# A change to a kernel

A Trainium2 kernel in raw Bass. Each change is traced through the code before it is run; then its result is given, and at the end why.

## The inputs

From the reference program:

~~~python
kernel_name = 'mk_hybrid_d1_jaxref_r8_079c1e'
~~~

The reference program's inputs, by name, type and shape:

~~~text
L0_attn_a_x: float32 [16, 512, 128]
L0_attn_a_norm_w: float32 [128]
L0_attn_a_in_proj_w: float32 [512, 128]
L0_attn_a_conv_w: float32 [256, 4]
L0_attn_a_conv_b: float32 [256]
L0_attn_a_x_proj_w: float32 [40, 256]
L0_attn_a_dt_w: float32 [256, 8]
L0_attn_a_dt_b: float32 [256]
L0_attn_a_A_log: float32 [256, 16]
L0_attn_a_Dp: float32 [256]
L0_attn_a_out_proj_w: float32 [128, 256]
L0_attn_a_ff_w1: float32 [128, 128]
L0_attn_a_ff_b1: float32 [128]
L0_attn_a_ff_w2: float32 [128, 128]
L0_attn_a_ff_b2: float32 [128]
L0_attn_a_ff_ln_w: float32 [128]
L0_attn_a_ff_ln_b: float32 [128]
L0_attn_b_W_in: float32 [128, 128]
L0_attn_b_b_in: float32 [128]
L0_attn_b_B_mat: float32 [128, 16]
L0_attn_b_C_mat: float32 [16, 128]
L0_attn_b_W_B: float32 [128, 128]
L0_attn_b_b_B: float32 [128]
L0_attn_b_W_D: float32 [128, 128]
L0_attn_b_b_D: float32 [128]
L0_attn_b_W_out: float32 [128, 128]
L0_attn_b_b_out: float32 [128]
L0_attn_b_W_ig: float32 [128, 16]
L0_attn_b_b_ig: float32 [16]
L0_attn_b_W_fg: float32 [128, 16]
L0_attn_b_b_fg: float32 [16]
L0_attn_b_gamma: float32 [128]
L0_attn_b_beta: float32 [128]
L0_ffn_w_q: float32 [128, 1024]
L0_ffn_keys: float32 [8, 32, 2, 64]
L0_ffn_w_down: float32 [8192, 128]
L0_ffn_w_up: float32 [8192, 128]
~~~

## The kernel

This version passes the check below. Parts that the changes do not touch are left out, as marked.

~~~python
from contextlib import ExitStack
import concourse.bass as bass
from concourse import mybir
ALU = mybir.AluOpType
ACT = mybir.ActivationFunctionType
F32 = mybir.dt.float32
BF16 = mybir.dt.bfloat16
I32 = mybir.dt.int32
U32 = mybir.dt.uint32
AX_X = mybir.AxisListType.X
P = 128
NB, T = 16, 512
NT = T // P
DI = 256
NH = DI // P
NS = 16
NK = 4
DR = 8
HEADS, KEYS, DK = 8, 32, 64
GR = 2 * HEADS
SIM = GR * KEYS
EPS = 1e-5
EXP_AND_LN = "natural_log_exp_and_others"
GELU_AND_TANH = "gelu_and_others"
SILU = "silu_and_others"
SIGMOID = "sigmoid_and_others"
BC = 2 * NS
PART = (0, 64, 96)
DT0 = 32
IG, FG, BX = 0, 32, 64
NDA = 4
NBC = 3
NP = 4
NCR = 1
BUFFER = [n % NP for n in range(NS)]
HALF = NT // 2
SPREAD = [(0, 0)] + [x for n in range(NS) for x in ((0, n + 1), (1, n)) if x[1] < NS]
LEAD = 3
PRE, CORE, POST = "pre", "core", "post"
OFFSET = {PRE: 1, CORE: 0, POST: -1}
DEPTH = 4
LAST_ITERATION = NB - 1 + DEPTH
LOOP_FROM, LOOP_TO = 5, 15
TURN = 4 * NS
TAPS_SLOT = 5
SLOTS = {
# ... lines 47 to 52 left out
    "pe_out": (POST, (0,)),
    "pe_ff1": (POST, (0,)),
    "pe_ff2": (POST, (5,)),
    "pe_ln_a": (POST, (10,)),
    "pe_turn_e1": (POST, (24,)),
    "pe_sim_e1": (POST, (30, 35, 43, 45)),
    "pe_flip_e1": (POST, (40, 49)),
    "pe_code_e1": (POST, (40, 50)),
    "pe_sum_e1": (POST, (89, 97)),
    "pe_turn_b": (POST, (118,)),
    "pe_xp": (POST, (118,)),
    "pe_gate": (POST, (119,)),
    "pe_y": (POST, (125,)),
    "pe_z": (POST, (138,)),
    "pe_ln_c": (POST, (139,)),
    "pe_turn_e2": (POST, (174,)),
    "pe_sim_e2": (POST, (175, 177, 182, 183)),
    "pe_flip_e2": (POST, (179, 185)),
    "pe_code_e2": (POST, (181, 190)),
    "pe_sum_e2": (POST, (245, 247)),
    "act_rstd_x": (PRE, (0,)),
    "act_rms_x": (PRE, (3,)),
    "act_keep_x": (PRE, (37,)),
    "act_norm_x": (PRE, (8,)),
# ... lines 77 to 85 left out
    "act_out": (POST, (1,)),
    "act_gelu": (POST, (7,)),
    "act_rstd_a": (POST, (8,)),
    "act_rstd_e1": (POST, (18,)),
    "act_norm_e1": (POST, (23,)),
    "act_turn_e1": (POST, (25,)),
    "act_flip_e1": (POST, (43, 49)),
    "act_gelu_e1": (POST, (74, 78)),
    "act_scale_e1": (POST, (76, 85, 87, 92)),
    "act_out_e1": (POST, (92, 101)),
    "act_rstd_b": (POST, (109,)),
    "act_norm_b": (POST, (112,)),
    "act_turn_b": (POST, (123,)),
    "act_xp": (POST, (124,)),
    "act_gate": (POST, (126,)),
    "act_tanh": (POST, (138,)),
    "act_rstd_c": (POST, (139,)),
    "act_rstd_e2": (POST, (157,)),
    "act_norm_e2": (POST, (173,)),
    "act_turn_e2": (POST, (175,)),
    "act_flip_e2": (POST, (180, 190)),
    "act_gelu_e2": (POST, (230, 240)),
    "act_scale_e2": (POST, (243, 246, 246, 247)),
    "act_out_e2": (POST, (250, 252)),
    "dve_stats_x": (PRE, (0,)),
    "dve_square_x": (PRE, (5,)),
    "dve_shift_x": (PRE, (9,)),
# ... lines 113 to 129 left out
    "pool_delta": (PRE, (63,)),
    "pool_x1": (POST, (11,)),
    "pool_x3": (POST, (140,)),
    "pool_fetch_e1": (POST, (56, 58, 63, 66)),
    "pool_fetch_e2": (POST, (205, 222, 223, 234)),
    "sp_xres": (POST, (26,)),
    "sp_store": (POST, (220,)),
}
LAST_SLOTS = {
    "pe_out": (POST, (0,)),
    "pe_ff1": (POST, (0,)),
    "pe_ff2": (POST, (0,)),
    "pe_ln_a": (POST, (9,)),
    "pe_turn_e1": (POST, (22,)),
    "pe_sim_e1": (POST, (22, 25, 31, 36)),
    "pe_flip_e1": (POST, (25, 42)),
    "pe_code_e1": (POST, (26, 48)),
    "pe_sum_e1": (POST, (83, 90)),
    "pe_turn_b": (POST, (116,)),
    "pe_xp": (POST, (121,)),
    "pe_gate": (POST, (124,)),
    "pe_y": (POST, (124,)),
    "pe_z": (POST, (144,)),
    "pe_ln_c": (POST, (147,)),
    "pe_turn_e2": (POST, (173,)),
    "pe_sim_e2": (POST, (175, 179, 182, 186)),
    "pe_flip_e2": (POST, (179, 189)),
    "pe_code_e2": (POST, (181, 190)),
    "pe_sum_e2": (POST, (248, 254)),
    "act_out": (POST, (0,)),
    "act_gelu": (POST, (0,)),
    "act_rstd_a": (POST, (3,)),
    "act_rstd_e1": (POST, (11,)),
    "act_norm_e1": (POST, (23,)),
    "act_turn_e1": (POST, (23,)),
    "act_flip_e1": (POST, (33, 47)),
    "act_gelu_e1": (POST, (76, 79)),
    "act_scale_e1": (POST, (82, 86, 89, 96)),
    "act_out_e1": (POST, (97, 102)),
    "act_rstd_b": (POST, (111,)),
    "act_norm_b": (POST, (113,)),
    "act_turn_b": (POST, (122,)),
    "act_xp": (POST, (124,)),
    "act_gate": (POST, (125,)),
    "act_tanh": (POST, (128,)),
    "act_rstd_c": (POST, (144,)),
    "act_rstd_e2": (POST, (151,)),
    "act_norm_e2": (POST, (169,)),
    "act_turn_e2": (POST, (172,)),
    "act_flip_e2": (POST, (184, 189)),
    "act_gelu_e2": (POST, (218, 250)),
    "act_scale_e2": (POST, (230, 248, 251, 251)),
    "act_out_e2": (POST, (253, 255)),
    "dve_x1": (POST, (6,)),
    "dve_stats_e1": (POST, (10,)),
    "dve_shift_e1": (POST, (20,)),
# ... lines 186 to 204 left out
POOL_STATES = (1, 9, 11)
DVE_STATES = tuple(n for n in range(NS) if n not in POOL_STATES)
def offset(phase, slot):
    return OFFSET[phase] - slot // TURN
def due(stage, i, q, slot):
    phase, slots = SLOTS[stage]
    last = isinstance(i, int) and i >= NB and stage in LAST_SLOTS
    for k, own in enumerate(slots):
        new = LAST_SLOTS[stage][1][k] if last else own
        both = last and i == NB and new // TURN < own // TURN
        for x in (own, new) if both else (new,):
            o = offset(phase, x)
            assert -DEPTH <= o <= OFFSET[phase] and new // TURN <= own // TURN
            if x % TURN == slot and (not isinstance(i, int) or 0 <= i + o < NB):
                yield i + o, (q + o) % 2, k
def at(b, per, k=0):
    return b * per + (k + 1)
def later(b):
    return not (isinstance(b, int) and b == 0)
def second(b):
    return not (isinstance(b, int) and b < 2)
def phases(i):
    return {p for p, o in OFFSET.items() if p != POST and 0 <= i + o < NB}
def run_pipeline(eng, iteration):
    iteration(-1, 1, phases(-1))
    for i in range(LOOP_FROM):
        iteration(i, i % 2, phases(i))
    every = {PRE, CORE}
    with eng.Fori(LOOP_FROM, LOOP_TO - 1, 2) as i:
        iteration(i, LOOP_FROM % 2, every)
        iteration(i + 1, 1 - LOOP_FROM % 2, every)
    for i in range(LOOP_TO, LAST_ITERATION + 1):
        iteration(i, i % 2, phases(i))
def build(nc, A):
    with ExitStack() as ctx:
        def sb(name, shape, dt=F32):
            return ctx.enter_context(nc.sbuf_tensor(name, shape, dt))
        def sem(name):
            return ctx.enter_context(nc.semaphore(name))
# ... lines 244 to 262 left out
        ident16 = sb("ident16", [P, P], BF16)
# ... lines 264 to 306 left out
        class Experts:
            def __init__(self, n):
# ... lines 309 to 327 left out
                self.normed = sem(f"e{n}_normed")
                self.turned = sem(f"e{n}_turned")
                self.turned_sb = sem(f"e{n}_turned_sb")
                self.sim = sem(f"e{n}_sim")
                self.topped = sem(f"e{n}_topped")
                self.masked = sem(f"e{n}_masked")
                self.flipped = sem(f"e{n}_flipped")
                self.flipped_sb = sem(f"e{n}_flipped_sb")
                self.coded = sem(f"e{n}_coded")
                self.picks = sem(f"e{n}_picks")
                self.indexed = sem(f"e{n}_indexed")
                self.opened = sem(f"e{n}_opened")
                self.fetched = [sem(f"e{n}_fetched{t}") for t in range(NT)]
                self.dotted = sem(f"e{n}_dotted")
# ... lines 342 to 346 left out
        e1, e2 = Experts(1), Experts(2)
        bcast = [ctx.enter_context(nc.psum_tensor(f"bcast{k}", [P, 1, T], F32)) for k in range(NBC)]
        ysum = ctx.enter_context(nc.psum_tensor("ysum", [P, NH, T], F32))
        bank = [ctx.enter_context(nc.psum_tensor(f"bank{k}", [P, T], F32)) for k in range(3)]
# ... lines 351 to 442 left out
        def everywhere(row):
            return row.partition_broadcast(P)
# ... lines 445 to 464 left out
        FIRST = len(first_loads) + len(first_padded)
        LOADS = len(loads)
        with nc.Block() as setup:
            @setup.sync
            def _(sp):
                sp.dma_start(x_in[:], A["x"][0]).then_inc(x_loaded, 16)
                for dst, src in first_loads[1::2]:
                    sp.dma_start(dst, src).then_inc(first_in, 16)
                sp.wait_ge(cleared, 1)
                for dst, src in first_padded[1::2]:
                    sp.dma_start(dst, src).then_inc(first_in, 16)
            @setup.gpsimd
            def _(pool):
                pool.memset(ident[:], 0.0).then_inc(made, 1)
                pool.wait_ge(made, 1)
                pool.affine_select(out=ident[:], in_=ident[:], compare_op=ALU.not_equal, fill=1.0, base=0,
                                   pattern=[[-1, P]], channel_multiplier=1).then_inc(made, 1)
                pool.iota(powers_i, pattern=[[2 * KEYS, P // KEYS]], base=127 + 2 * KEYS - 2,
                          channel_multiplier=-2).then_inc(made, 1)
                pool.wait_ge(made, 3)
                pool.tensor_scalar(out=powers_i, in0=powers_i, scalar1=0.0, scalar2=254.0, op0=ALU.max,
                                   op1=ALU.min).then_inc(made, 1)
                pool.wait_ge(made, 4)
                pool.tensor_scalar(out=powers_i, in0=powers_i, scalar1=float(1 << 23), scalar2=None,
                                   op0=ALU.mult).then_inc(made, 1)
                pool.wait_ge(made, 5)
                pool.affine_select(out=powers_f, in_=powers_f, compare_op=ALU.is_ge, fill=0.0, base=0,
                                   pattern=[[-KEYS, P // KEYS]], channel_multiplier=1).then_inc(made, 1)
                pool.wait_ge(made, 6)
                pool.affine_select(out=powers_f, in_=powers_f, compare_op=ALU.is_ge, fill=0.0, base=KEYS - 1,
                                   pattern=[[KEYS, P // KEYS]], channel_multiplier=-1).then_inc(made, 1)
            @setup.vector
            def _(dve):
                for tile in (w_xproj, w_dt, w_gate, w_c):
                    nc.vector.memset(tile[:], 0.0)
                nc.vector.memset(b_gate[:], 0.0).then_inc(cleared, 1)
                for tile in (xrT, split[0], split[1], dbl, gates):
                    nc.vector.memset(tile[:], 0.0)
                nc.vector.memset(dA[:, :, :, 0:1], 0.0)
                nc.vector.memset(eps[:], EPS)
                dve.wait_ge(made, 7)
                nc.vector.tensor_copy(powers[:], powers_f)
                nc.vector.tensor_copy(ident16[:], ident[:])
                nc.vector.tensor_scalar(minus[:], ident[:], -1.0, None, ALU.mult)
                dve.wait_ge(cleared, 1)
                nc.vector.tensor_tensor(pick[:], ident[:, 0:BC], ident[:, PART[1]:PART[1] + BC],
                                        ALU.add).then_inc(cleared, 1)
                dve.wait_ge(cleared, 2)
                nc.vector.tensor_tensor(pick[:], pick[:], ident[:, PART[2]:PART[2] + BC], ALU.add)
            @setup.scalar
            def _(act):
                for dst, src in first_loads[0::2]:
                    act.dma_start(dst, src).then_inc(first_in, 16)
                act.wait_ge(cleared, 1)
                for dst, src in first_padded[0::2]:
                    act.dma_start(dst, src).then_inc(first_in, 16)
        def multiplied(c, n):
            if n in POOL_STATES:
                return pool_read, at(c, len(POOL_STATES), POOL_STATES.index(n))
            return read_out, at(c, len(DVE_STATES), DVE_STATES.index(n))
        def spread_used(c, k):
            w, n = SPREAD[k]
            if w == 0:
                return fed, at(c, NS, n)
            if n in POOL_STATES:
                return c_kept, at(c, len(POOL_STATES), POOL_STATES.index(n))
            return multiplied(c, n)
        block = ctx.enter_context(nc.Block())
        @block.sync
        def _(sp):
            def iteration(i, q, has):
                if isinstance(i, int) and i == -1:
                    for dst, src in loads:
                        sp.dma_start(dst, src).then_inc(weights_in, 16)
                b = {p: i + o for p, o in OFFSET.items()}
                if PRE in has:
                    n = b[PRE]
                    if later(n):
                        sp.wait_ge(p_normed, at(n - 1, 1))
                        sp.wait_ge(p_kept, at(n - 1, 1))
                    if later(n):
                        sp.dma_start(x_in[:], A["x"][n]).then_inc(x_loaded, 16)
                for slot in range(TURN):
                    for m, r, _ in due("sp_xres", i, q, slot):
                        if later(m):
                            sp.wait_ge(x1_done, at(m - 1, 1))
                        sp.dma_start(x_res[:].rearrange("p (a d) -> p a d", a=NT),
                                     A["x"][m]).then_inc(xres_loaded, 16)
                    for m, r, _ in due("sp_store", i, q, slot):
                        sp.wait_ge(e2.added, at(m, 2, 1))
                        sp.dma_start(A["y"][m], x3[r][:]).then_inc(stored, 16)
            run_pipeline(sp, iteration)
            sp.wait_ge(stored, 16 * NB)
        @block.tensor
        def _(pe):
            busy, half_done = {}, set()
            def claim(k, i):
                assert k not in half_done
                if k in busy:
                    s, per, nth, off = busy[k]
                    pe.wait_ge(s, at(i + off, per, nth))
            def fill(k, i, m, stage, step, s, per, nth=0):
                phase, slots = SLOTS[stage]
                busy[k] = (s, per, nth, m - i if isinstance(i, int) else offset(phase, slots[step]))
            def turn(k, src, s):
                for t in range(NT):
                    mm = nc.tensor.transpose(bank[k][:, t * P:(t + 1) * P], src[:, t, :], ident[:])
                mm.then_inc(s, 1)
            def token_major(k, src, weight, rest_of, centring, s):
                for t in range(NT):
                    tok = slice(t * P, (t + 1) * P)
                    nc.tensor.matmul(bank[k][:, tok], src[:, tok], weight[:], start=True, stop=False,
                                     skip_group_check=True)
                    mm = nc.tensor.matmul(bank[k][:, tok], rest_of[:, tok], centring[:], start=False,
                                          stop=True, skip_group_check=True)
                mm.then_inc(s, 1)
            def experts_sim(e, k, i, m, stage, t):
                claim(k, i)
                if t == 0:
                    pe.wait_ge(e.turned_sb, at(m, 1))
                nc.tensor.matmul(bank[k][:], e.xnT[:, t * P:(t + 1) * P], w_sim[:], start=True,
                                 stop=True).then_inc(e.sim, 1)
                fill(k, i, m, stage, t, e.masked, NT, t)
            def experts_flip(e, k, i, m, stage, half):
                claim(k, i)
                pe.wait_ge(e.masked, at(m, NT, (half + 1) * HALF - 1))
                flat = bank[k][:].bitcast(BF16)
                for t in range(HALF):
                    for c in range(SIM // P):
                        mm = nc.tensor.transpose(flat[:, t * SIM + c * P:t * SIM + (c + 1) * P],
                                                 e.mask[:, t, c * P:(c + 1) * P], ident16[:])
                mm.then_inc(e.flipped, 1)
                fill(k, i, m, stage, half, e.flipped_sb, 2, half)
            def experts_code(e, k, i, m, stage, half):
                claim(k, i)
                pe.wait_ge(e.flipped_sb, at(m, 2, half))
                for t in range(HALF):
                    for c in range(SIM // P):
                        at_g = t * GR + c * (P // KEYS)
                        mm = nc.tensor.matmul(bank[k][:, at_g:at_g + P // KEYS], e.flip[:, t, c * P:(c + 1) * P],
                                              powers[:], start=True, stop=True, skip_group_check=True)
                mm.then_inc(e.coded, 1)
                fill(k, i, m, stage, half, e.indexed, 2, half)
            def experts_sum(e, k, i, m, stage, half, residual):
                tiles = slice(half * HALF, (half + 1) * HALF)
                total = bank[k][:].rearrange("p (t d) -> p t d", t=NT)[:, tiles, :]
# ... lines 611 to 615 left out
                nc.tensor.matmul(total, ident[:], residual[:, tiles, :], start=True, stop=False,
                                 skip_group_check=True)
                pe.wait_ge(e.scaled, at(m, NT, (half + 1) * HALF - 1))
                for h in range(HEADS):
                    mm = nc.tensor.matmul(total, ident[:], e.rows[:, tiles, h, P:2 * P], start=False,
                                          stop=(h == HEADS - 1), skip_group_check=True)
                mm.then_inc(e.summed, 1)
                if half == 1:
                    half_done.remove(k)
# ... lines 625 to 638 left out
            def iteration(i, q, has):
# ... lines 640 to 645 left out
                def spread(c, part, k):
                    w, n = SPREAD[k]
                    if k == 0:
                        pe.wait_ge(split_done, at(c, 1))
                    if k >= NBC:
                        pe.wait_ge(*spread_used(c, k - NBC))
                    elif later(c):
                        pe.wait_ge(*spread_used(c - 1, max(x for x in range(2 * NS) if x % NBC == k)))
                    r = w * NS + n
                    nc.tensor.matmul(bcast[k % NBC][:, 0, :], pick[:, r:r + 1].to_broadcast([P, P]), part[:],
                                     start=True, stop=True).then_inc((b_spread, c_spread)[w], 1)
                for slot in range(TURN):
# ... lines 658 to 660 left out
                    if CORE in has and part == 0:
# ... lines 662 to 666 left out
                        for k in [n - 1] * (n > 0) + [n] * (n == NS - 1):
                            pe.wait_ge(*multiplied(c, k))
                            for j in range(NH):
                                mm = nc.tensor.matmul(ysum[:, j, :], ident[:], hp[:, BUFFER[k], j, :],
                                                      start=(k == 0), stop=(k == NS - 1))
                            mm.then_inc(y_sum, 1)
                    for m, r, _ in due("pe_skip", i, q, slot):
                        pe.wait_ge(skip_scaled, at(m, 1))
                        for j in range(NH):
                            nc.tensor.matmul(ysum[:, j, :], ident[:], ucs[r][:, j, :], start=False, stop=False)
                    for m, r, k in due("pe_sim_e2", i, q, slot):
                        experts_sim(e2, 0, i, m, "pe_sim_e2", k)
                    for m, r, k in due("pe_flip_e2", i, q, slot):
                        experts_flip(e2, 0, i, m, "pe_flip_e2", k)
                    for m, r, k in due("pe_code_e2", i, q, slot):
                        experts_code(e2, 0, i, m, "pe_code_e2", k)
                    for m, r, _ in due("pe_turn_x", i, q, slot):
                        claim(0, i)
                        pe.wait_ge(p_normed, at(m, 1))
                        turn(0, xr, p_turned)
                        fill(0, i, m, "pe_turn_x", 0, p_turned_sb, 1)
                    for m, r, k in due("pe_conv", i, q, slot):
# ... lines 689 to 696 left out
                        else:
                            mm = nc.tensor.matmul(bank[0][:], w_res[:, (k - NH) * P:(k - NH + 1) * P],
                                                  xrT[:, NK - 1:NK - 1 + T], start=True, stop=True)
                        mm.then_inc(conv_mm, 1)
                        fill(0, i, m, "pe_conv", k, conv_sb, 2 * NH, k)
                    for m, r, _ in due("pe_xproj", i, q, slot):
                        claim(0, i)
                        pe.wait_ge(silu_done, at(m, 1))
                        for j in range(NH):
                            mm = nc.tensor.matmul(bank[0][:], w_xproj[:, j, :], ucs[r][:, j, :],
                                                  start=(j == 0), stop=(j == NH - 1))
                        mm.then_inc(dbl_mm, 1)
                        fill(0, i, m, "pe_xproj", 0, dbl_sb, 1)
                    for m, r, k in due("pe_rest", i, q, slot):
# ... lines 711 to 721 left out
                    for m, r, _ in due("pe_turn_e2", i, q, slot):
                        claim(0, i)
                        pe.wait_ge(e2.normed, at(m, 1))
                        turn(0, e2.xn, e2.turned)
                        fill(0, i, m, "pe_turn_e2", 0, e2.turned_sb, 1)
# ... lines 727 to 731 left out
                    for m, r, _ in due("pe_out", i, q, slot):
# ... lines 733 to 738 left out
                        for t in range(NT):
                            mm = nc.tensor.matmul(bank[1][:, t * P:(t + 1) * P], xn0[r][:, t, :], ident[:],
                                                  start=False, stop=True, skip_group_check=True)
                        mm.then_inc(a_out, 1)
                        fill(1, i, m, "pe_out", 0, a_out_sb, 1)
                    for m, r, _ in due("pe_ff1", i, q, slot):
                        claim(1, i)
                        pe.wait_ge(a_out_sb, at(m, 1))
                        nc.tensor.matmul(bank[1][:], w_ff1[:], outT[:], start=True, stop=True).then_inc(a_h1, 1)
                        fill(1, i, m, "pe_ff1", 0, a_h1_sb, 1)
                    for m, r, _ in due("pe_ff2", i, q, slot):
# ... lines 750 to 758 left out
                        claim(1, i)
                        pe.wait_ge(e1.normed, at(m, 1))
                        turn(1, e1.xn, e1.turned)
                        fill(1, i, m, "pe_turn_e1", 0, e1.turned_sb, 1)
                    for m, r, k in due("pe_sim_e1", i, q, slot):
                        experts_sim(e1, 1, i, m, "pe_sim_e1", k)
                    for m, r, k in due("pe_flip_e1", i, q, slot):
                        experts_flip(e1, 1, i, m, "pe_flip_e1", k)
                    for m, r, k in due("pe_code_e1", i, q, slot):
                        experts_code(e1, 1, i, m, "pe_code_e1", k)
                    for m, r, _ in due("pe_z", i, q, slot):
                        claim(2, i)
                        pe.wait_ge(b_y_sb, at(m, 1))
                        token_major(2, xnbT, w_y, xpT, centre, b_z)
# ... lines 773 to 784 left out
                    for m, r, _ in due("pe_xp", i, q, slot):
                        claim(2, i)
                        pe.wait_ge(b_turned_sb, at(m, 1))
                        nc.tensor.matmul(bank[2][:], w_xp[:], xnbT[:], start=True, stop=True).then_inc(b_xp_mm, 1)
                        fill(2, i, m, "pe_xp", 0, b_xp_sb, 1)
                    for m, r, _ in due("pe_gate", i, q, slot):
                        claim(2, i)
                        pe.wait_ge(b_xp_sb, at(m, 1))
                        nc.tensor.matmul(bank[2][:], w_gate[:], xpT[:], start=True, stop=True).then_inc(b_gate_mm, 1)
                        fill(2, i, m, "pe_gate", 0, b_fed, 1)
                    for m, r, _ in due("pe_y", i, q, slot):
                        claim(2, i)
                        nc.tensor.matmul(bank[2][:], w_d[:], xpT[:], start=True, stop=False)
                        pe.wait_ge(b_scanned, at(m, 1))
                        nc.tensor.matmul(bank[2][:], w_c[:], gates[:], start=False, stop=True).then_inc(b_y_mm, 1)
                        fill(2, i, m, "pe_y", 0, b_y_sb, 1)
                    for m, r, k in due("pe_sum_e2", i, q, slot):
# ... lines 802 to 804 left out
        def _(act):
            table = [None]
            def needs(name):
                if table[0] != name:
                    act.preload_act_table_set(name)
                    table[0] = name
            def inverse_root(var, ln, out, logged, ln_at, done, scale=1.0):
                nc.scalar.activation(ln[:], var, ACT.Ln, bias=eps[:, 0:1], scale=scale).then_inc(logged, 1)
                act.wait_ge(logged, ln_at)
                nc.scalar.activation(out[:], ln[:], ACT.Exp, scale=-0.5).then_inc(done, 1)
            def normalise(dst, src, scale, offset, s):
                for t in range(NT):
                    op = nc.scalar.activation(dst[:, t, :], src[:, t, :], ACT.Identity, scale=scale[:, t:t + 1],
                                              bias=offset[:, t:t + 1])
                op.then_inc(s, 1)
            def tokens(k):
                return bank[k][:].rearrange("p (t d) -> p t d", t=NT)
            def squared(k, out, total, s, m):
                if later(m):
                    act.wait_ge(s, at(m - 1, 1))
                for t in range(NT):
                    op = nc.scalar.activation(out[:, t, :], tokens(k)[:, t, :], ACT.Square,
                                              accum_out=total[:, t:t + 1])
                op.then_inc(s, 1)
                act.wait_ge(s, at(m, 1))
            def experts_rstd(e, m):
                needs(EXP_AND_LN)
                act.wait_ge(e.stats, at(m, 2, 1))
                inverse_root(e.mv[:, :, 1], e.ln, e.rs, e.logged, at(m, 1), e.rstd)
            def experts_norm(e, rows, m):
                act.wait_ge(e.shifted, at(m, 1))
                if later(m):
                    act.wait_ge(e.turned, at(m - 1, 1))
                    act.wait_ge(e.dotted, at(m - 1, NT, NT - 1))
                normalise(e.xn, rows, e.rs, e.off, e.normed)
            def experts_turned(e, k, m):
                act.wait_ge(e.turned, at(m, 1))
                nc.scalar.activation(e.xnT[:], bank[k][:], ACT.Copy).then_inc(e.turned_sb, 1)
            def experts_flip(e, k, m, half):
                act.wait_ge(e.flipped, at(m, 2, half))
                if half == 1:
                    act.wait_ge(e.coded, at(m, 2, 0))
                elif later(m):
                    act.wait_ge(e.coded, at(m - 1, 2, 1))
                nc.scalar.activation(e.flip[:].rearrange("p t g -> p (t g)"), bank[k][:].bitcast(BF16),
                                     ACT.Copy).then_inc(e.flipped_sb, 1)
            def experts_gelu(e, m, half):
                tiles = slice(half * HALF, (half + 1) * HALF)
                needs(GELU_AND_TANH)
                act.wait_ge(e.dotted, at(m, NT, (half + 1) * HALF - 1))
                nc.scalar.activation(e.act[:, tiles, :], e.dot[:, tiles, :], ACT.Gelu).then_inc(e.gelu, 1)
            def experts_out(e, k, dst, m, half):
                tiles = slice(half * HALF, (half + 1) * HALF)
                act.wait_ge(e.summed, at(m, 2, half))
                nc.scalar.activation(dst[:, tiles, :], tokens(k)[:, tiles, :], ACT.Copy).then_inc(e.added, 1)
            def experts_scale(e, m, t):
                if t % HALF == 0:
                    act.wait_ge(e.weighed, at(m, 2, t // HALF))
                for h in range(HEADS):
                    row = e.rows[:, t, h, P:2 * P]
                    op = nc.scalar.activation(row, row, ACT.Copy, scale=e.coef[:, t, h:h + 1])
                op.then_inc(e.scaled, 1)
            def iteration(i, q, has):
# ... lines 868 to 884 left out
                for slot in range(TURN):
                    n, part = divmod(slot, TURN // NS)
                    if CORE in has and part == 0:
                        for k in range(LEAD + 1) if n == 0 else [n + LEAD] if n + LEAD < NS else []:
                            decays_of(k)
                        if n in POOL_STATES:
# ... lines 891 to 896 left out
                            nc.scalar.activation(c_row[:, k % NCR, :], bcast[SPREAD.index((1, n)) % NBC][:, 0, :],
                                                 ACT.Copy).then_inc(c_kept, 1)
                    for m, r, _ in due("act_rstd_x", i, q, slot):
                        needs(EXP_AND_LN)
# ... lines 901 to 916 left out
                        nc.scalar.activation(outT[:], bank[1][:], ACT.Identity,
                                             bias=b_ff2[:, 0:1]).then_inc(a_out_sb, 1)
                    for m, r, _ in due("act_tanh", i, q, slot):
                        needs(GELU_AND_TANH)
                        act.wait_ge(b_y_mm, at(m, 1))
                        nc.scalar.activation(xnbT[:], bank[2][:], ACT.Tanh, bias=b_d[:, 0:1]).then_inc(b_y_sb, 1)
                    for m, r, k in due("act_flip_e1", i, q, slot):
                        experts_flip(e1, 1, m, k)
                    for m, r, k in due("act_gelu_e1", i, q, slot):
                        experts_gelu(e1, m, k)
                    for m, r, _ in due("act_gelu", i, q, slot):
                        needs(GELU_AND_TANH)
                        act.wait_ge(a_h1, at(m, 1))
                        nc.scalar.activation(h1T[:], bank[1][:], ACT.Gelu, bias=b_ff1[:, 0:1]).then_inc(a_h1_sb, 1)
# ... lines 931 to 966 left out
                    for m, r, _ in due("act_turn_x", i, q, slot):
                        act.wait_ge(p_turned, at(m, 1))
                        nc.scalar.activation(xrT[:, NK - 1:NK - 1 + T], bank[0][:], ACT.Copy).then_inc(p_turned_sb, 1)
                    for m, r, k in due("act_conv", i, q, slot):
                        act.wait_ge(conv_mm, at(m, 2 * NH, k))
# ... lines 972 to 983 left out
                    for m, r, _ in due("act_dbl", i, q, slot):
                        act.wait_ge(dbl_mm, at(m, 1))
                        nc.scalar.activation(dbl[:], bank[0][:], ACT.Copy)
                        nc.scalar.activation(split[r][:], bank[0][:], ACT.Copy).then_inc(dbl_sb, 1)
                    for m, r, k in due("act_split", i, q, slot):
                        act.wait_ge(rest_mm, at(m, 2, k))
                        nc.scalar.activation(split[r][PART[k + 1]:, :], bank[0][PART[k + 1]:, :],
                                             ACT.Copy).then_inc((part2, split_done)[k], 1)
                    for m, r, k in due("act_soft", i, q, slot):
                        act.wait_ge(dt_mm, at(m, NH, k))
# ... lines 994 to 1021 left out
                    for m, r, _ in due("act_turn_b", i, q, slot):
                        act.wait_ge(b_turned, at(m, 1))
                        nc.scalar.activation(xnbT[:], bank[2][:], ACT.Copy).then_inc(b_turned_sb, 1)
                    for m, r, _ in due("act_xp", i, q, slot):
                        act.wait_ge(b_xp_mm, at(m, 1))
# ... lines 1027 to 1033 left out
                    for m, r, _ in due("act_rstd_e2", i, q, slot):
                        experts_rstd(e2, m)
                    for m, r, _ in due("act_norm_e2", i, q, slot):
                        experts_norm(e2, x3[r], m)
                    for m, r, _ in due("act_turn_e2", i, q, slot):
                        experts_turned(e2, 0, m)
                    for m, r, k in due("act_flip_e2", i, q, slot):
                        experts_flip(e2, 0, m, k)
                    for m, r, k in due("act_gelu_e2", i, q, slot):
                        experts_gelu(e2, m, k)
                    for m, r, t in due("act_scale_e2", i, q, slot):
                        experts_scale(e2, m, t)
                    for m, r, k in due("act_out_e2", i, q, slot):
                        experts_out(e2, 1, x3[r], m, k)
# ... lines 1048 to 1050 left out
        def _(dve):
            def statistics(src, st, mv, s, base):
                for t in range(NT):
                    op = nc.vector.bn_stats(st[:, t, :], src[:, t, :])
                op.then_inc(s, 1)
                dve.wait_ge(s, base)
                nc.vector.memset(idle_dve[:], 0.0)
                for t in range(NT):
                    op = nc.vector.bn_aggr(mv[:, t, :], st[:, t, :])
                op.then_inc(s, 1)
            def tokens(k):
                return bank[k][:].rearrange("p (t d) -> p t d", t=NT)
            def negative_mean(out, mv, scale, s):
                nc.vector.scalar_tensor_tensor(out=out[:], in0=mv[:, :, 0], scalar=-1.0, in1=scale[:],
                                               op0=ALU.mult, op1=ALU.mult).then_inc(s, 1)
            def residual(dst, k, scale, rest_of, s):
                for t in range(NT):
                    op = nc.vector.scalar_tensor_tensor(out=dst[:, t, :], in0=tokens(k)[:, t, :],
                                                        scalar=scale[:, t:t + 1], in1=rest_of[:, t, :],
                                                        op0=ALU.mult, op1=ALU.add)
                op.then_inc(s, 1)
            def experts_top(e, k, n, t):
                half, place = divmod(t, HALF)
                dve.wait_ge(e.sim, at(n, NT, t))
                sims = bank[k][:].rearrange("p (g k) -> p g k", g=GR)
                nc.vector.tensor_reduce(e.top[:, t, :], sims, AX_X, ALU.max).then_inc(e.topped, 1)
                if half == 1:
                    dve.wait_ge(e.flipped, at(n, 2, 0))
                elif later(n):
                    dve.wait_ge(e.flipped, at(n - 1, 2, 1))
                dve.wait_ge(e.topped, at(n, NT, t))
                nc.vector.tensor_tensor(e.mask[:, place, :].rearrange("p (g k) -> p g k", g=GR), sims,
                                        e.top[:, t, :].unsqueeze(2).to_broadcast([P, GR, KEYS]),
                                        ALU.is_equal).then_inc(e.masked, 1)
            def experts_index(e, k, n, half):
                tiles = slice(half * HALF, (half + 1) * HALF)
                codes = bank[k][:].bitcast(I32)[:, 0:HALF * GR].rearrange("p (t g) -> p t g", t=HALF)
                dve.wait_ge(e.coded, at(n, 2, half))
                nc.vector.tensor_scalar(e.bits[:, tiles, :], codes, 23, None,
                                        ALU.logical_shift_right).then_inc(e.picks, 1)
# ... lines 1091 to 1100 left out
            def experts_dot(e, n, t):
                dve.wait_ge(e.fetched[t], (n + 1) * (16 * HEADS))
                for h in range(HEADS):
                    row = e.rows[:, t, h, 0:P]
                    op = nc.vector.tensor_tensor_reduce(row, row, e.xn[:, t, :], 1.0, 0.0, ALU.mult, ALU.add,
                                                        e.dot[:, t, h:h + 1])
                op.then_inc(e.dotted, 1)
            def experts_weigh(e, n, half):
                tiles = slice(half * HALF, (half + 1) * HALF)
                dve.wait_ge(e.gelu, at(n, 2, half))
                nc.vector.scalar_tensor_tensor(out=e.coef[:, tiles, :], in0=e.score[:, tiles, :], scalar=0.0,
                                               in1=e.act[:, tiles, :], op0=ALU.max,
                                               op1=ALU.mult).then_inc(e.weighed, 1)
            def scale_taps():
                dve.wait_ge(first_in, 16 * FIRST)
                nc.vector.tensor_scalar(in_t, in_t, norm_w[:, 0:1], None, ALU.mult).then_inc(tapped, 1)
                dve.wait_ge(tapped, 1)
                nc.vector.tensor_copy(w_res[:], in_t[:, DI:2 * DI])
                for k in range(NK):
                    op = nc.vector.tensor_tensor(w_taps[:, k, :], in_t[:, 0:DI], taps[:, k, :], ALU.mult)
                op.then_inc(tapped, 1)
# ... lines 1122 to 1149 left out
                def spread_tile(w, n):
                    return bcast[SPREAD.index((w, n)) % NBC][:].to_broadcast([P, NH, T])
                def feed(c, src, n):
                    if n == 0:
                        dve.wait_ge(du_done, at(c, 1))
                    dve.wait_ge(b_spread, at(c, NS, n))
                    before = [k for k in range(n) if BUFFER[k] == BUFFER[n]]
                    if before:
                        dve.wait_ge(y_sum, at(c, NS, before[-1]))
                    elif later(c):
                        dve.wait_ge(y_sum, at(c - 1, NS, max(k for k in range(NS) if BUFFER[k] == BUFFER[n])))
                    nc.vector.tensor_tensor(hp[:, BUFFER[n], :, :], src[:], spread_tile(0, n),
                                            ALU.mult).then_inc(fed, 1)
# ... lines 1163 to 1264 left out
        def _(pool):
            def fetch(e, n, t):
                if t % HALF == 0:
                    pool.wait_ge(e.indexed, at(n, 2, t // HALF))
                    if later(n):
                        pool.wait_ge(e.summed, at(n - 1, 2, t // HALF))
                    pool.sem_inc(e.opened, 1)
                for h in range(HEADS):
                    pool.indirect_dma_start(
                        e.rows[:, t, h, :], None, A["experts"],
                        bass.IndirectOffsetOnAxis(ap=e.index[:, t, h:h + 1], axis=0)).then_inc(e.fetched[t], 16)
            def iteration(i, q, has):
                if isinstance(i, int) and i == 0:
                    pool.wait_ge(cleared, 8)
                b = {p: i + o for p, o in OFFSET.items()}
                for slot in range(TURN):
                    n, part = divmod(slot, TURN // NS)
                    if CORE in has and part == 0 and n in POOL_STATES:
                        c, k = b[CORE], POOL_STATES.index(n)
                        pool.wait_ge(scanned, at(c, NS, n))
                        pool.wait_ge(c_kept, at(c, len(POOL_STATES), k))
                        state = hp[:, BUFFER[n], :, :]
                        pool.tensor_tensor(state, state,
                                           c_row[:, k % NCR, :].unsqueeze(1).to_broadcast([P, NH, T]),
                                           ALU.mult).then_inc(pool_read, 1)
                    for m, r, _ in due("pool_x1", i, q, slot):
                        rows = x_res[:].rearrange("p (t d) -> p t d", t=NT)
                        pool.wait_ge(xres_loaded, (m + 1) * 16)
                        pool.tensor_tensor(rows, rows, ln_b[:].unsqueeze(1).to_broadcast([P, NT, P]),
                                           ALU.add).then_inc(a_shift, 1)
                    for m, r, _ in due("pool_x3", i, q, slot):
                        pool.wait_ge(e1.added, at(m, 2, 1))
                        pool.wait_ge(b_turned, at(m, 1))
                        pool.tensor_tensor(xnb[:], x2[:], beta[:].unsqueeze(1).to_broadcast([P, NT, P]),
                                           ALU.add).then_inc(c_shift, 1)
                    for m, r, _ in due("pool_delta", i, q, slot):
                        pool.wait_ge(dt_log, at(m, 1))
                        pool.tensor_tensor(delta[r][:], delta[r][:], du[r][:], ALU.add).then_inc(delta_done, 1)
                        pool.wait_ge(delta_done, at(m, 1))
                        if second(m):
                            pool.wait_ge(fed, at(m - 2, NS, NS - 1))
                        pool.tensor_tensor(du[r][:], delta[r][:], ucs[r][:, 0:NH, :], ALU.mult).then_inc(du_done, 1)
                    for m, r, t in due("pool_fetch_e2", i, q, slot):
                        fetch(e2, m, t)
                    for m, r, t in due("pool_fetch_e1", i, q, slot):
                        fetch(e1, m, t)
            run_pipeline(pool, iteration)
def kernel(**inputs):
# ... lines 1313 to 1315 left out
    def a(name):
        return np.asarray(inputs["L0_attn_a_" + name])
    def b(name):
        return np.asarray(inputs["L0_attn_b_" + name])
    def f(name):
        return np.asarray(inputs["L0_ffn_" + name])
    def halves(v):
        return v.reshape(NH, P, -1).transpose(1, 0, 2)
# ... lines 1324 to 1349 left out
    tensors = {k: nc.dram_tensor("in_" + k, v.shape, mybir.dt.from_np(v.dtype), kind="ExternalInput").ap()
               for k, v in data.items()}
    tensors["x"] = tensors["x"].rearrange("b (t p) d -> b p t d", p=P)
    y = nc.dram_tensor("y", (NB, T, P), F32, kind="ExternalOutput").ap()
# ... lines 1354 to 1357 left out
~~~

## The check

Each version is built for the chip and then run in the instruction-level simulator with its race detector on. The run must end, and the outputs must be finite and agree with the reference within bounds. A version can fail by a data race, a semaphore race, a deadlock, NaN or inf, wrong values, a read of memory that it has not written, or a refusal by the build. The simulator fills memory that was never written with NaN and refuses most reads of bytes that still belong to an earlier tile.

## Change 1, to the kernel above

~~~diff
--- before.py
+++ after.py
@@ -34,6 +34,7 @@
 NCR = 1
 BUFFER = [n % NP for n in range(NS)]
 HALF = NT // 2
+FLIPS = 16 * HALF * (SIM // P)
 SPREAD = [(0, 0)] + [x for n in range(NS) for x in ((0, n + 1), (1, n)) if x[1] < NS]
 LEAD = 3
 PRE, CORE, POST = "pre", "core", "post"
@@ -56,7 +57,6 @@
     "pe_ln_a": (POST, (10,)),
     "pe_turn_e1": (POST, (24,)),
     "pe_sim_e1": (POST, (30, 35, 43, 45)),
-    "pe_flip_e1": (POST, (40, 49)),
     "pe_code_e1": (POST, (40, 50)),
     "pe_sum_e1": (POST, (89, 97)),
     "pe_turn_b": (POST, (118,)),
@@ -67,7 +67,6 @@
     "pe_ln_c": (POST, (139,)),
     "pe_turn_e2": (POST, (174,)),
     "pe_sim_e2": (POST, (175, 177, 182, 183)),
-    "pe_flip_e2": (POST, (179, 185)),
     "pe_code_e2": (POST, (181, 190)),
     "pe_sum_e2": (POST, (245, 247)),
     "act_rstd_x": (PRE, (0,)),
@@ -89,7 +88,7 @@
     "act_rstd_e1": (POST, (18,)),
     "act_norm_e1": (POST, (23,)),
     "act_turn_e1": (POST, (25,)),
-    "act_flip_e1": (POST, (43, 49)),
+    "sp_flip_e1": (POST, (43, 49)),
     "act_gelu_e1": (POST, (74, 78)),
     "act_scale_e1": (POST, (76, 85, 87, 92)),
     "act_out_e1": (POST, (92, 101)),
@@ -103,7 +102,7 @@
     "act_rstd_e2": (POST, (157,)),
     "act_norm_e2": (POST, (173,)),
     "act_turn_e2": (POST, (175,)),
-    "act_flip_e2": (POST, (180, 190)),
+    "sp_flip_e2": (POST, (180, 190)),
     "act_gelu_e2": (POST, (230, 240)),
     "act_scale_e2": (POST, (243, 246, 246, 247)),
     "act_out_e2": (POST, (250, 252)),
@@ -133,7 +132,7 @@
     "pool_fetch_e1": (POST, (56, 58, 63, 66)),
     "pool_fetch_e2": (POST, (205, 222, 223, 234)),
     "sp_xres": (POST, (26,)),
-    "sp_store": (POST, (220,)),
+    "sp_store": (POST, (255,)),
 }
 LAST_SLOTS = {
     "pe_out": (POST, (0,)),
@@ -142,7 +141,6 @@
     "pe_ln_a": (POST, (9,)),
     "pe_turn_e1": (POST, (22,)),
     "pe_sim_e1": (POST, (22, 25, 31, 36)),
-    "pe_flip_e1": (POST, (25, 42)),
     "pe_code_e1": (POST, (26, 48)),
     "pe_sum_e1": (POST, (83, 90)),
     "pe_turn_b": (POST, (116,)),
@@ -153,7 +151,6 @@
     "pe_ln_c": (POST, (147,)),
     "pe_turn_e2": (POST, (173,)),
     "pe_sim_e2": (POST, (175, 179, 182, 186)),
-    "pe_flip_e2": (POST, (179, 189)),
     "pe_code_e2": (POST, (181, 190)),
     "pe_sum_e2": (POST, (248, 254)),
     "act_out": (POST, (0,)),
@@ -162,7 +159,7 @@
     "act_rstd_e1": (POST, (11,)),
     "act_norm_e1": (POST, (23,)),
     "act_turn_e1": (POST, (23,)),
-    "act_flip_e1": (POST, (33, 47)),
+    "sp_flip_e1": (POST, (33, 47)),
     "act_gelu_e1": (POST, (76, 79)),
     "act_scale_e1": (POST, (82, 86, 89, 96)),
     "act_out_e1": (POST, (97, 102)),
@@ -176,7 +173,7 @@
     "act_rstd_e2": (POST, (151,)),
     "act_norm_e2": (POST, (169,)),
     "act_turn_e2": (POST, (172,)),
-    "act_flip_e2": (POST, (184, 189)),
+    "sp_flip_e2": (POST, (184, 189)),
     "act_gelu_e2": (POST, (218, 250)),
     "act_scale_e2": (POST, (230, 248, 251, 251)),
     "act_out_e2": (POST, (253, 255)),
@@ -331,8 +328,8 @@
                 self.sim = sem(f"e{n}_sim")
                 self.topped = sem(f"e{n}_topped")
                 self.masked = sem(f"e{n}_masked")
+                self.opened_flip = sem(f"e{n}_opened_flip")
                 self.flipped = sem(f"e{n}_flipped")
-                self.flipped_sb = sem(f"e{n}_flipped_sb")
                 self.coded = sem(f"e{n}_coded")
                 self.picks = sem(f"e{n}_picks")
                 self.indexed = sem(f"e{n}_indexed")
@@ -532,6 +529,18 @@
         block = ctx.enter_context(nc.Block())
         @block.sync
         def _(sp):
+            def flip(e, n, half):
+                sp.wait_ge(e.masked, at(n, NT, (half + 1) * HALF - 1))
+                sp.sem_inc(e.opened_flip, 1)
+                if half == 1:
+                    sp.wait_ge(e.coded, at(n, 2, 0))
+                elif later(n):
+                    sp.wait_ge(e.coded, at(n - 1, 2, 1))
+                sp.sem_inc(e.opened_flip, 1)
+                for t in range(HALF):
+                    for c in range(SIM // P):
+                        chunk = slice(c * P, (c + 1) * P)
+                        sp.dma_start_transpose(e.flip[:, t, chunk], e.mask[:, t, chunk]).then_inc(e.flipped, 16)
             def iteration(i, q, has):
                 if isinstance(i, int) and i == -1:
                     for dst, src in loads:
@@ -550,6 +559,10 @@
                             sp.wait_ge(x1_done, at(m - 1, 1))
                         sp.dma_start(x_res[:].rearrange("p (a d) -> p a d", a=NT),
                                      A["x"][m]).then_inc(xres_loaded, 16)
+                    for m, r, k in due("sp_flip_e2", i, q, slot):
+                        flip(e2, m, k)
+                    for m, r, k in due("sp_flip_e1", i, q, slot):
+                        flip(e1, m, k)
                     for m, r, _ in due("sp_store", i, q, slot):
                         sp.wait_ge(e2.added, at(m, 2, 1))
                         sp.dma_start(A["y"][m], x3[r][:]).then_inc(stored, 16)
@@ -585,19 +598,9 @@
                 nc.tensor.matmul(bank[k][:], e.xnT[:, t * P:(t + 1) * P], w_sim[:], start=True,
                                  stop=True).then_inc(e.sim, 1)
                 fill(k, i, m, stage, t, e.masked, NT, t)
-            def experts_flip(e, k, i, m, stage, half):
-                claim(k, i)
-                pe.wait_ge(e.masked, at(m, NT, (half + 1) * HALF - 1))
-                flat = bank[k][:].bitcast(BF16)
-                for t in range(HALF):
-                    for c in range(SIM // P):
-                        mm = nc.tensor.transpose(flat[:, t * SIM + c * P:t * SIM + (c + 1) * P],
-                                                 e.mask[:, t, c * P:(c + 1) * P], ident16[:])
-                mm.then_inc(e.flipped, 1)
-                fill(k, i, m, stage, half, e.flipped_sb, 2, half)
             def experts_code(e, k, i, m, stage, half):
                 claim(k, i)
-                pe.wait_ge(e.flipped_sb, at(m, 2, half))
+                pe.wait_ge(e.flipped, at(m, 2, half) * FLIPS)
                 for t in range(HALF):
                     for c in range(SIM // P):
                         at_g = t * GR + c * (P // KEYS)
@@ -676,8 +679,6 @@
                             nc.tensor.matmul(ysum[:, j, :], ident[:], ucs[r][:, j, :], start=False, stop=False)
                     for m, r, k in due("pe_sim_e2", i, q, slot):
                         experts_sim(e2, 0, i, m, "pe_sim_e2", k)
-                    for m, r, k in due("pe_flip_e2", i, q, slot):
-                        experts_flip(e2, 0, i, m, "pe_flip_e2", k)
                     for m, r, k in due("pe_code_e2", i, q, slot):
                         experts_code(e2, 0, i, m, "pe_code_e2", k)
                     for m, r, _ in due("pe_turn_x", i, q, slot):
@@ -762,8 +763,6 @@
                         fill(1, i, m, "pe_turn_e1", 0, e1.turned_sb, 1)
                     for m, r, k in due("pe_sim_e1", i, q, slot):
                         experts_sim(e1, 1, i, m, "pe_sim_e1", k)
-                    for m, r, k in due("pe_flip_e1", i, q, slot):
-                        experts_flip(e1, 1, i, m, "pe_flip_e1", k)
                     for m, r, k in due("pe_code_e1", i, q, slot):
                         experts_code(e1, 1, i, m, "pe_code_e1", k)
                     for m, r, _ in due("pe_z", i, q, slot):
@@ -840,14 +839,6 @@
             def experts_turned(e, k, m):
                 act.wait_ge(e.turned, at(m, 1))
                 nc.scalar.activation(e.xnT[:], bank[k][:], ACT.Copy).then_inc(e.turned_sb, 1)
-            def experts_flip(e, k, m, half):
-                act.wait_ge(e.flipped, at(m, 2, half))
-                if half == 1:
-                    act.wait_ge(e.coded, at(m, 2, 0))
-                elif later(m):
-                    act.wait_ge(e.coded, at(m - 1, 2, 1))
-                nc.scalar.activation(e.flip[:].rearrange("p t g -> p (t g)"), bank[k][:].bitcast(BF16),
-                                     ACT.Copy).then_inc(e.flipped_sb, 1)
             def experts_gelu(e, m, half):
                 tiles = slice(half * HALF, (half + 1) * HALF)
                 needs(GELU_AND_TANH)
@@ -920,8 +911,6 @@
                         needs(GELU_AND_TANH)
                         act.wait_ge(b_y_mm, at(m, 1))
                         nc.scalar.activation(xnbT[:], bank[2][:], ACT.Tanh, bias=b_d[:, 0:1]).then_inc(b_y_sb, 1)
-                    for m, r, k in due("act_flip_e1", i, q, slot):
-                        experts_flip(e1, 1, m, k)
                     for m, r, k in due("act_gelu_e1", i, q, slot):
                         experts_gelu(e1, m, k)
                     for m, r, _ in due("act_gelu", i, q, slot):
@@ -1037,8 +1026,6 @@
                         experts_norm(e2, x3[r], m)
                     for m, r, _ in due("act_turn_e2", i, q, slot):
                         experts_turned(e2, 0, m)
-                    for m, r, k in due("act_flip_e2", i, q, slot):
-                        experts_flip(e2, 0, m, k)
                     for m, r, k in due("act_gelu_e2", i, q, slot):
                         experts_gelu(e2, m, k)
                     for m, r, t in due("act_scale_e2", i, q, slot):
@@ -1075,9 +1062,9 @@
                 sims = bank[k][:].rearrange("p (g k) -> p g k", g=GR)
                 nc.vector.tensor_reduce(e.top[:, t, :], sims, AX_X, ALU.max).then_inc(e.topped, 1)
                 if half == 1:
-                    dve.wait_ge(e.flipped, at(n, 2, 0))
+                    dve.wait_ge(e.flipped, at(n, 2, 0) * FLIPS)
                 elif later(n):
-                    dve.wait_ge(e.flipped, at(n - 1, 2, 1))
+                    dve.wait_ge(e.flipped, at(n - 1, 2, 1) * FLIPS)
                 dve.wait_ge(e.topped, at(n, NT, t))
                 nc.vector.tensor_tensor(e.mask[:, place, :].rearrange("p (g k) -> p g k", g=GR), sims,
                                         e.top[:, t, :].unsqueeze(2).to_broadcast([P, GR, KEYS]),
~~~

### Trace

1. The diff in order.
 - `FLIPS = 16 * HALF * (SIM // P)`: HALF=2, SIM=16*32=512, so 16*2*4 = 128.
 - SLOTS and LAST_SLOTS: the `pe_flip_*` entries go, and `act_flip_*` become `sp_flip_*` at the same slots. `sp_store` moves from 220 to 255 in SLOTS.
 - Experts: `opened_flip` is added and `flipped_sb` removed.
 - SP: new `flip`, reading `e.mask`, writing `e.flip`, raising `e.flipped`; dispatched after `sp_xres` and before `sp_store`.
 - PE: `experts_flip` is removed; `experts_code` waits on `e.flipped`.
 - ACT: `experts_flip` is removed with both calls.
 - DVE: the two `e.flipped` waits are scaled by FLIPS.

2. Does the DMA move the same data? Removed: transposing `e.mask[:, t, chunk]` into bank columns `t*SIM + c*P`, then a copy to `e.flip` flattened as (t g). New: `e.flip[:, t, chunk]` from `e.mask[:, t, chunk]`, a [128,128] transpose to the same place. The old bf16 bitcast with `ident16` points to a 2-byte mask, and `e.flip` received the bf16 copy. The Trainium skill's DMA page requires an HWDGE queue, an SBUF destination, 2-byte data, a partition count that is a multiple of 16 and 32-byte alignment. SP, 128 partitions, and offsets t*1024+c*256 bytes fit; the tensor bases are declared in `__init__`, left out. Both operands step partitions only in dim 0.

3. Are counts right? One flip issues 2*4 = 8 DMAs of 16, or 128. For n=0, `at(0,2,0)*128 = 128` and `at(0,2,1)*128 = 256`. For n=7: 1920 and 2048. For n=15: 3968 and 4096, the final total 16*2*128. The symbolic form is only a linear expression multiplied by a constant, like `(n + 1) * (16 * HEADS)`. Counts agree.

4. Can 128 be reached with some half-0 DMA unfinished, filled by half-1 increments? SP half 1 needs `e.masked >= at(n,4,3) = 4n+4`. DVE reaches tile 2 only past `dve.wait_ge(e.flipped, at(n, 2, 0) * FLIPS)`, so all eight half-0 DMAs have landed before any half-1 DMA starts. Half 0 of n+1 needs masked 4(n+1)+2, and DVE tile 0 of n+1 first waits for flipped 256(n+1). The eight DMAs in one batch are unordered, but only their full sum is awaited. No partial sum is ever consumed.

5. Are later increments ordered after every wait? PE's half-0 wait precedes its `e.coded` increment; SP half 1 waits `e.coded >= 2n+1` before issuing. PE's half-1 wait precedes coded 2n+2, which SP awaits for half 0 of n+1 through `at(n - 1, 2, 1)`. DVE tiles 2 and 3 both wait for 128(2n+1), and both precede masked 4n+4. Tiles 0 and 1 likewise precede masked 4n+2. Every waiter has passed before the next increments. `opened_flip` is raised by SP alone and no printed line waits on it; it replaces `flipped_sb`, so the semaphore total is unchanged.

6. Buffer hazards. `e.mask` is written by DVE, and `masked` rides on that write, so SP reads after completion. The next overwrite waits for flipped in full; the page states that full 16s mean landed data. `e.flip` is overwritten only after the previous half's `e.coded`, attached to the last matmul of the batch; matmuls complete in program order by the TensorE page. PE reads flip after the full count. Both directions are closed.

7. PSUM after removal of the flip stage. `experts_code` begins with `claim(k, i)`. With sim tile 1 as the previous user of bank 0 or 1, it waits `e.masked`, attached to DVE's last read of that bank. Any intervening stage on bank 0 leaves its own `fill`. After code, `fill(... e.indexed ...)` protects the next sim. The ACT copy that `flipped_sb` covered no longer exists. Adjustment of `busy` between iterations sits in omitted lines. The bank order stays guarded.

8. Lost transitive waits on ACT: ACT used to wait on `e.flipped` and `e.coded`. `experts_turned` overwrites `xnT` after `e.turned`, raised by PE after the preceding batch's sims in matmul order. `experts_norm` has its own waits on `turned` and `dotted`. `experts_gelu` waits `dotted`, downstream of fetch, index and code. Nothing printed leaned on the removed waits.

9. Does SP's in-order stream deadlock? Steady positions in iteration i: x load; xres slot 26 (m=i-1); e1 flips 43 and 49 (m=i-1); e2 flips 180→52 and 190→62 (m=i-3); store 255→63 (m=i-4). The store waits for `e2.added`, made by `act_out_e2` at 250→58 and 252→60, fed by PE sums at 53 and 55. Had the store stayed at slot 28, it would stand ahead of flips that PE needs at 40 and 53, before the sums; 63 avoids that. PE code e1 at 40 waits on SP's flip at 43, whose forerunners include the x load, xres and the previous iteration's store, whose producers precede PE slot 40. PE code e2 at 53 needs SP through e1 half 1, hence sim e1 at 43, 45 and DVE masks. PE has passed those sims. No cycle on printed slots.

10. First and last trips. The x load at iteration i, n=i+1, needs `p_normed` and `p_kept` of batch i, made in iteration i-1 (slots 8, 37); still before it. At i=1, e1 has m=0: half 0 skips the coded wait and proceeds on masked 2. At i=16 the last slots apply: e1 flips 33 and 47, code 26 and 48, sims 22, 25, 31, 36; code half 0 awaits a flip fed by sims already issued. For i=17, e2 flips fall at 56 and 61, code at 53 and 62, sums at 56 and 62, ACT output at 61 and 63. A store at 63 follows both flips. At i=19 the store is m=15, matching `16 * NB`.

11. Could LAST_SLOTS hold an earlier `sp_store`? Lines 186 to 204 are left out. An entry below slot 56 would block SP before e2's flip in iteration 17 and create a cycle through PE code and sum. The printed lines show no such entry, so this remains an unseen risk.

12. X-bar streams and delay of the store. All transposes issue from SP, so no second transposing stream exists; pool's gathers are not transposing, and the DMA page permits ordinary DMAs alongside. The later store reads `x3[r]`, two-buffered; reuse is two batches later, after slot 63 in issue order. The `stored` wait guarding it is in omitted code, and a semaphore guard is independent of the slot.

13. Weighing: no certain fault is found. The riskiest new access is SP's DMA into `e.flip` against PE's read, closed by the `e.coded` waits and `at(m, 2, half) * FLIPS`. Residual risks are a hidden last-slot store causing deadlock, and builder acceptance of `dma_start_transpose`, which cannot be settled here. The forecast is a pass.

Verdict before the run: it passes the check (chance of passing: 73 in 100).

### Result

The version passed the check.

## Why change 1 passed

A near version deadlocked:

~~~text
DeadlockException: Deadlock detected!
simulate(): machine quiescent with 33 timeline(s) still parked — deadlock:
  core 0 I-1804: parked on SemWait { wait: SyncWait { sync_type: semaphore, id: 110, ant_name: Some("e1_flipped"), wait_mode: sem_ge_imm, wait_value: Some(896), wait_reg: None }, receive_overhead_ns: 29 }
  core 0 I-251: parked on SemWait { wait: SyncWait { sync_type: semaphore, id: 149, ant_name: Some("e2_added"), wait_mode: sem_ge_imm, wait_value: Some(2), wait_reg: None }, receive_overhead_ns: 0 }
[cut]
~~~

From that version to this one:

~~~diff
--- before.py
+++ after.py
@@ -133,5 +133,5 @@
     "pool_fetch_e2": (POST, (205, 222, 223, 234)),
     "sp_xres": (POST, (26,)),
-    "sp_store": (POST, (220,)),
+    "sp_store": (POST, (255,)),
 }
 LAST_SLOTS = {
@@ -329,4 +329,5 @@
                 self.topped = sem(f"e{n}_topped")
                 self.masked = sem(f"e{n}_masked")
+                self.opened_flip = sem(f"e{n}_opened_flip")
                 self.flipped = sem(f"e{n}_flipped")
                 self.coded = sem(f"e{n}_coded")
@@ -531,8 +532,10 @@
             def flip(e, n, half):
                 sp.wait_ge(e.masked, at(n, NT, (half + 1) * HALF - 1))
+                sp.sem_inc(e.opened_flip, 1)
                 if half == 1:
                     sp.wait_ge(e.coded, at(n, 2, 0))
                 elif later(n):
                     sp.wait_ge(e.coded, at(n - 1, 2, 1))
+                sp.sem_inc(e.opened_flip, 1)
                 for t in range(HALF):
                     for c in range(SIM // P):
~~~

The rule comes from the code: SP runs its stream in order, so a blocked `sp_store` holds every flip behind it. The store of batch i-4 waits on `e2.added`. `act_out_e2` raises it at 58 and 60 of iteration i, after PE sums at 53 and 55.

Slot 220 put that store at 28, ahead of the e1 flips at 43 and 49. PE's code e1 at 40 waits for a flip, and PE reaches the sums only after it.

The message fits iteration 4. `e2_added` at 2 is `at(0, 2, 1)`, the store of batch 0. `e1_flipped` at 896 is 7*128, `at(3, 2, 0) * FLIPS` of batch 3, awaited by PE's code and DVE's third mask. The message does not name the engines, so the pairing is likely, though both values match.

`"sp_store": (POST, (255,))` moves the store to 63 of the same iteration. Both e1 flips and the e2 flips at 52 and 62 then precede it.

The data side is closed as well. Each half adds 8*16 = 128, and the next half's DMAs wait for masks made after the previous full count and for `e.coded`. The near version also lacks the `opened_flip` increments; their separate effect is not run.

The trace in hindsight. The forecast was right. Step 9 decided it: it placed the old store at slot 28 and the new one at 63, and saw that the old place stands before flips that PE needs ahead of its sums. The near version's message matches that cycle. Steps 3 to 6 close the counts and both buffer directions. 

Steps 7, 11 and 12 leaned on left-out lines: bank hand-over between iterations, a possible `sp_store` entry in `LAST_SLOTS`, and the guard on `x3`. Steps 2 and 13 left tensor alignment and builder acceptance of `dma_start_transpose` open. The result settles the build and the simulated run; it does not settle the chip.

To carry over. When work moves onto a queue that already holds a blocking wait, find the slot where that wait's producer runs, and check that nothing the producer needs is queued behind the wait.
